# Weight and node-feature loads moved from a separate setup phase into the edge-ordering phase, with SBUF allocation reordered

A Trainium2 kernel in raw Bass, reviewed for correctness before it was run.

## The reference

~~~python
import numpy as np
import jax
import jax.numpy as jnp
def _softmax(x, axis=-1):
    return jax.nn.softmax(x, axis=axis)
def _gelu(x):
    return jax.nn.gelu(x, approximate=True)
def _silu(x):
    return jax.nn.silu(x)
def _sigmoid(x):
    return jax.nn.sigmoid(x)
def _layernorm(x, axis=-1, eps=1e-05):
    m = jnp.mean(x, axis=axis, keepdims=True)
    v = jnp.var(x, axis=axis, keepdims=True)
    return (x - m) / jnp.sqrt(v + eps)
def _scatter_add(tgt, idx, src, axis=0):
    return tgt.at[idx].add(src)
def _segment_sum(src, seg, n):
    return jax.ops.segment_sum(src, seg, n)
kernel_name = 'mk_gnn_preln_d4_gnn_r16_62891c'
def setup_inputs(seed: int=0):
    np.random.seed(seed)
    _w = jnp.asarray
    def _rec_inputs():
        import jax
        import jax.numpy as jnp
        _gk = jax.random.key(seed)
        x = -0.000202 + 1 * jax.random.normal(jax.random.fold_in(_gk, 1), (3125, 128), jnp.float32)
        src = jax.random.randint(jax.random.fold_in(_gk, 2), (100000,), 0, 3125, jnp.int32)
        dst = jnp.minimum((3125 * jax.random.uniform(jax.random.fold_in(_gk, 3), (100000,)) ** 2.0).astype(jnp.int32), 49999)
        _o = jnp.argsort(dst, stable=True)
        src = src[_o]
        dst = dst[_o]
        edge_attr_64 = -7.08334e-05 + 0.999895 * jax.random.normal(jax.random.fold_in(_gk, 11), (100000, 64), jnp.float32)
        edge_type_16 = jax.random.randint(jax.random.fold_in(_gk, 14), (100000,), 0, 16, jnp.int32)
        return (x, src, dst, edge_attr_64, edge_type_16)
    x, src, dst, edge_attr_64, edge_type_16 = _rec_inputs()
    def _L0_gnn_setup():
        import jax, jax.numpy as jnp
        import numpy as np
        N, E = (3125, 37500)
        NODE_DIM, EDGE_DIM, MSG_DIM = (128, 64, 128)
        key = jax.random.key(seed)
        ks = jax.random.split(key, 8)
        s = 0.05
        return {'node_features': jax.random.normal(ks[0], (N, NODE_DIM), jnp.float32), 'edge_features': jax.random.normal(ks[1], (E, EDGE_DIM), jnp.float32), 'edge_index': jax.random.randint(ks[2], (2, E), 0, N, jnp.int32), 'We1': jax.random.normal(ks[3], (2 * NODE_DIM + EDGE_DIM, 32), jnp.float32) * s, 'be1': jnp.zeros((32,), jnp.float32), 'We2': jax.random.normal(ks[4], (32, MSG_DIM), jnp.float32) * s, 'be2': jnp.zeros((MSG_DIM,), jnp.float32), 'Wn1': jax.random.normal(ks[5], (NODE_DIM + MSG_DIM, 64), jnp.float32) * s, 'bn1': jnp.zeros((64,), jnp.float32), 'Wn2': jax.random.normal(ks[6], (64, MSG_DIM), jnp.float32) * s, 'bn2': jnp.zeros((MSG_DIM,), jnp.float32)}
    _L0_gnn_all = _L0_gnn_setup()
    _L0_gnn_in = {k: v for k, v in _L0_gnn_all.items() if k in ('We1', 'be1', 'We2', 'be2', 'Wn1', 'bn1', 'Wn2', 'bn2')}
    del _L0_gnn_all
    def _L1_gnn_setup():
        import jax, jax.numpy as jnp
        import numpy as np
        N_NODES = 3125
        ELU_ALPHA = 0.2
        def _elu(v, alpha):
            return jnp.where(v > 0, v, alpha * jnp.expm1(v))
        key = jax.random.key(seed)
        k1, k2, k3, k4, k5 = jax.random.split(key, 5)
        fin, H, F = (128, 4, 32)
        E = 100000
        return {'x': jax.random.normal(k1, (N_NODES, fin), dtype=jnp.float32), 'W': jax.random.normal(k2, (fin, H * F), dtype=jnp.float32) * (1.414 / np.sqrt(fin)), 'a_src': jax.random.normal(k3, (H, F), dtype=jnp.float32) * 0.1, 'a_tgt': jax.random.normal(k4, (H, F), dtype=jnp.float32) * 0.1, 'edge_index': jax.random.randint(k5, (E, 2), 0, N_NODES, dtype=jnp.int64)}
    _L1_gnn_all = _L1_gnn_setup()
    _L1_gnn_in = {k: v for k, v in _L1_gnn_all.items() if k in ('W', 'a_src', 'a_tgt')}
    del _L1_gnn_all
    def _L2_gnn_setup():
        import jax, jax.numpy as jnp
        import numpy as np
        N = 3125
        E = 100000
        IN_C = 128
        OUT_C = 128
        HEADS = 8
        HFD = OUT_C // HEADS
        NEG_SLOPE = 0.2
        key = jax.random.key(seed)
        k1, k2, k3, k4, k5 = jax.random.split(key, 5)
        node_feats = jax.random.normal(k1, (N, IN_C), dtype=jnp.float32)
        edge_index = jax.random.randint(k2, (2, E), 0, N, dtype=jnp.int64)
        W = jax.random.normal(k3, (OUT_C, IN_C), dtype=jnp.float32) * (1.0 / np.sqrt(IN_C))
        a_left = jax.random.normal(k4, (HFD, HEADS), dtype=jnp.float32) * 0.1
        a_right = jax.random.normal(k5, (HFD, HEADS), dtype=jnp.float32) * 0.1
        bias = jnp.zeros((OUT_C,), dtype=jnp.float32)
        return {'node_feats': node_feats, 'edge_index': edge_index, 'W': W, 'a_left': a_left, 'a_right': a_right, 'bias': bias}
    _L2_gnn_all = _L2_gnn_setup()
    _L2_gnn_in = {k: v for k, v in _L2_gnn_all.items() if k in ('W', 'a_left', 'a_right', 'bias')}
    del _L2_gnn_all
    def _L3_gnn_setup():
        import jax, jax.numpy as jnp
        import numpy as np
        N_NODES = 6250
        N_EDGES = 37500
        D_IN = 128
        D_OUT = 128
        N_REL = 16
        N_BASES = 8
        key = jax.random.key(seed)
        ks = jax.random.split(key, 6)
        x = jax.random.normal(ks[0], (N_NODES, D_IN), dtype=jnp.float32)
        edge_index = jax.random.randint(ks[1], (2, N_EDGES), 0, N_NODES, dtype=jnp.int64)
        edge_type = jax.random.randint(ks[2], (N_EDGES,), 0, N_REL, dtype=jnp.int64)
        b_lim = float(np.sqrt(6.0 / (D_IN + D_OUT)))
        c_lim = float(np.sqrt(6.0 / (N_REL + N_BASES)))
        w_lim = float(np.sqrt(6.0 / (D_IN + D_OUT)))
        bases = jax.random.uniform(ks[3], (N_BASES, D_IN, D_OUT), jnp.float32, -b_lim, b_lim)
        coefficients = jax.random.uniform(ks[4], (N_REL, N_BASES), jnp.float32, -c_lim, c_lim)
        w_self = jax.random.uniform(ks[5], (D_OUT, D_IN), jnp.float32, -w_lim, w_lim)
        return {'x': x, 'edge_index': edge_index, 'edge_type': edge_type, 'bases': bases, 'coefficients': coefficients, 'w_self': w_self}
    _L3_gnn_all = _L3_gnn_setup()
    _L3_gnn_in = {k: v for k, v in _L3_gnn_all.items() if k in ('bases', 'coefficients', 'w_self')}
    del _L3_gnn_all
    return {'x': x, 'src': src, 'dst': dst, 'edge_attr_64': edge_attr_64, 'edge_type_16': edge_type_16, 'L0_gnn_We1': _L0_gnn_in['We1'], 'L0_gnn_be1': _L0_gnn_in['be1'], 'L0_gnn_We2': _L0_gnn_in['We2'], 'L0_gnn_be2': _L0_gnn_in['be2'], 'L0_gnn_Wn1': _L0_gnn_in['Wn1'], 'L0_gnn_bn1': _L0_gnn_in['bn1'], 'L0_gnn_Wn2': _L0_gnn_in['Wn2'], 'L0_gnn_bn2': _L0_gnn_in['bn2'], 'L1_gnn_W': _L1_gnn_in['W'], 'L1_gnn_a_src': _L1_gnn_in['a_src'], 'L1_gnn_a_tgt': _L1_gnn_in['a_tgt'], 'L2_gnn_W': _L2_gnn_in['W'], 'L2_gnn_a_left': _L2_gnn_in['a_left'], 'L2_gnn_a_right': _L2_gnn_in['a_right'], 'L2_gnn_bias': _L2_gnn_in['bias'], 'L3_gnn_bases': _L3_gnn_in['bases'], 'L3_gnn_coefficients': _L3_gnn_in['coefficients'], 'L3_gnn_w_self': _L3_gnn_in['w_self']}
def reference(x, src, dst, edge_attr_64, edge_type_16, L0_gnn_We1, L0_gnn_be1, L0_gnn_We2, L0_gnn_be2, L0_gnn_Wn1, L0_gnn_bn1, L0_gnn_Wn2, L0_gnn_bn2, L1_gnn_W, L1_gnn_a_src, L1_gnn_a_tgt, L2_gnn_W, L2_gnn_a_left, L2_gnn_a_right, L2_gnn_bias, L3_gnn_bases, L3_gnn_coefficients, L3_gnn_w_self):
    import jax
    import jax.numpy as jnp
    def _L0_gnn_ref(node_features, edge_features, edge_index, We1, be1, We2, be2, Wn1, bn1, Wn2, bn2):
        import jax, jax.numpy as jnp
        import numpy as np
        N, E = (3125, 37500)
        NODE_DIM, EDGE_DIM, MSG_DIM = (128, 64, 128)
        src, dst = (edge_index[0], edge_index[1])
        src_f = node_features[src]
        dst_f = node_features[dst]
        edge_in = jnp.concatenate([src_f, dst_f, edge_features], axis=1)
        h = jax.nn.relu(edge_in @ We1 + be1)
        edge_msg = jax.nn.relu(h @ We2 + be2)
        node_in = jnp.concatenate([dst_f, edge_msg], axis=1)
        h2 = jax.nn.relu(node_in @ Wn1 + bn1)
        node_msg = jax.nn.relu(h2 @ Wn2 + bn2)
        agg = jax.ops.segment_sum(node_msg, dst, num_segments=node_features.shape[0])
        return node_features + agg
    def _L1_gnn_ref(x, W, a_src, a_tgt, edge_index):
        import jax, jax.numpy as jnp
        import numpy as np
        N_NODES = 3125
        ELU_ALPHA = 0.2
        def _elu(v, alpha):
            return jnp.where(v > 0, v, alpha * jnp.expm1(v))
        N = x.shape[0]
        H, F = a_src.shape
        xp = (x @ W).reshape(N, H, F)
        s_src = jnp.einsum('nhf,hf->nh', xp, a_src)
        s_tgt = jnp.einsum('nhf,hf->nh', xp, a_tgt)
        src = edge_index[:, 0]
        tgt = edge_index[:, 1]
        e = _elu(s_src[src] + s_tgt[tgt], ELU_ALPHA)
        m = jax.ops.segment_max(e, tgt, num_segments=N)
        m = jnp.where(jnp.isfinite(m), m, 0.0)
        ex = jnp.exp(e - m[tgt])
        denom = jax.ops.segment_sum(ex, tgt, num_segments=N)
        alpha = ex / denom[tgt]
        msg = alpha[:, :, None] * xp[src]
        out = jax.ops.segment_sum(msg, tgt, num_segments=N)
        return out.reshape(N, H * F)
    def _L2_gnn_ref(node_feats, edge_index, W, a_left, a_right, bias):
        import jax, jax.numpy as jnp
        import numpy as np
        N = 3125
        E = 100000
        IN_C = 128
        OUT_C = 128
        HEADS = 8
        HFD = OUT_C // HEADS
        NEG_SLOPE = 0.2
        n = node_feats.shape[0]
        emb = (node_feats @ W.T).reshape(n, HEADS, HFD)
        left = jnp.einsum('nhc,ch->nh', emb, a_left)
        right = jnp.einsum('nhc,ch->nh', emb, a_right)
        src = edge_index[0]
        dst = edge_index[1]
        e = left[src] + right[dst]
        e = jnp.where(e >= 0, e, NEG_SLOPE * e)
        w = jnp.exp(e)
        denom = jax.ops.segment_sum(w, dst, num_segments=n)
        attn = w / denom[dst]
        msg = emb[src] * attn[:, :, None]
        out = jax.ops.segment_sum(msg, dst, num_segments=n)
        out = out.reshape(n, HEADS * HFD) + bias
        return out
    def _L3_gnn_ref(x, edge_index, edge_type, bases, coefficients, w_self):
        import jax, jax.numpy as jnp
        import numpy as np
        N_NODES = 6250
        N_EDGES = 37500
        D_IN = 128
        D_OUT = 128
        N_REL = 16
        N_BASES = 8
        out = x @ w_self.T
        weights = jnp.einsum('rb,bio->rio', coefficients, bases)
        row, col = (edge_index[0], edge_index[1])
        xc = x[col]
        n_rel = weights.shape[0]
        msg = jnp.zeros((xc.shape[0], w_self.shape[0]), dtype=x.dtype)
        for r in range(n_rel):
            sel = (edge_type == r)[:, None]
            msg = msg + jnp.where(sel, xc @ weights[r], jnp.zeros((), x.dtype))
        out = out.at[row].add(msg)
        return out
    edge_index = jnp.stack([src, dst])
    edge_index_t = jnp.stack([src, dst], axis=1)
    h = jnp.maximum(_layernorm(x, axis=-1), 0.0)
    x = x + _L0_gnn_ref(h, edge_attr_64, edge_index, L0_gnn_We1, L0_gnn_be1, L0_gnn_We2, L0_gnn_be2, L0_gnn_Wn1, L0_gnn_bn1, L0_gnn_Wn2, L0_gnn_bn2)
    h = jnp.maximum(_layernorm(x, axis=-1), 0.0)
    x = x + _L1_gnn_ref(h, L1_gnn_W, L1_gnn_a_src, L1_gnn_a_tgt, edge_index_t)
    h = jnp.maximum(_layernorm(x, axis=-1), 0.0)
    x = x + _L2_gnn_ref(h, edge_index, L2_gnn_W, L2_gnn_a_left, L2_gnn_a_right, L2_gnn_bias)
    h = jnp.maximum(_layernorm(x, axis=-1), 0.0)
    x = x + _L3_gnn_ref(h, edge_index, edge_type_16, L3_gnn_bases, L3_gnn_coefficients, L3_gnn_w_self)
    return x
_drawn_inputs = setup_inputs
def setup_inputs(seed=0):
    import zlib
    import numpy as np
    out = dict(_drawn_inputs(seed))
    spreads = {'L0_gnn_be1': (0.0, 0.8),
     'L0_gnn_be2': (0.0, 0.1),
     'L0_gnn_bn1': (0.0, 0.1),
     'L0_gnn_bn2': (0.0, 0.1),
     'L2_gnn_bias': (0.0, 0.432)}
    factors = {'edge_attr_64': 8.0,
     'L1_gnn_a_src': 4.37,
     'L1_gnn_a_tgt': 8.0,
     'L2_gnn_a_left': 8.0,
     'L2_gnn_a_right': 8.0}
    for name, (base, spread) in spreads.items():
        noise = np.random.default_rng([zlib.crc32(name.encode()), seed]).standard_normal(out[name].shape)
        drawn = base * np.exp(spread * noise) if base else spread * noise
        out[name] = jnp.asarray(drawn.astype(out[name].dtype))
    for name, factor in factors.items():
        out[name] = (out[name] * factor).astype(out[name].dtype)
    return out
~~~

## The kernel before

This version passed the check below.

Parts that the change does not touch are left out, as marked.

~~~python
from contextlib import ExitStack
import concourse.bass as bass
from concourse import mybir
ALU = mybir.AluOpType
ACT = mybir.ActivationFunctionType
AX = mybir.AxisListType
F32 = mybir.dt.float32
I32 = mybir.dt.int32
BF16 = mybir.dt.bfloat16
F16 = mybir.dt.float16
P = 128
N_NODES = 3125
N_BINS = -(-N_NODES // P)
N_ROWS = N_BINS * P
FULL = N_NODES // P
LAST = N_NODES - FULL * P
D = 128
N_EDGES = 100000
SORT_P = 125
SORT_J = N_EDGES // SORT_P
TILES = 4
BLOCK = TILES * P
N_BLOCKS = (N_EDGES + N_BINS * (BLOCK - 1)) // BLOCK
UNROLL = 10
N_BLOCKS = -(-N_BLOCKS // UNROLL) * UNROLL
N_POS = N_BLOCKS * BLOCK
EDGE_D = 64
N_REL, N_BASES = 16, 8
HID1, HID2 = 32, 64
IN_D = EDGE_D + HID1
EPS = 1e-5
BIG = 1e30
DW = 4
SW = 2
# ... lines 35 to 52 left out
class Chain:
    def __init__(self, eng, sem):
        self.eng, self.sem, self.n = eng, sem, 0
    def do(self, ins):
        self.n += 1
        ins.then_inc(self.sem, 1)
        self.eng.wait_ge(self.sem, self.n)
class Core:
    def __init__(self, nc, tag):
        self.nc, self.tag, self.ctx, self.taken = nc, tag, ExitStack(), []
    def __enter__(self):
        return self
    def __exit__(self, kind, *a):
        if kind is None:
# ... lines 67 to 69 left out
    def sb(self, name, shape, dt=F32):
        return self.ctx.enter_context(self.nc.sbuf_tensor(f"{self.tag}_{name}", shape, dt))
    def ps(self, name, shape=(P, 512)):
        return self.ctx.enter_context(self.nc.psum_tensor(f"{self.tag}_ps_{name}", list(shape), F32))
    def sem(self, name):
        self.taken.append(self.nc.alloc_semaphore(name=f"{self.tag}_s_{name}"))
        return self.taken[-1]
    def sems(self, name, n):
        return [self.sem(f"{name}{i}") for i in range(n)]
    def block(self):
        return self.ctx.enter_context(self.nc.Block())
def constants(nc, g):
    with Core(nc, "con") as c:
        s_c = c.sem("c")
        block = c.block()
        @block.gpsimd
        def _(gp):
            ch = Chain(gp, s_c)
            ch.do(gp.memset(g.ident[:], 0.0))
            ch.do(gp.affine_select(out=g.ident[:], in_=g.ident[:], compare_op=ALU.not_equal, fill=1.0,
                                   base=0, pattern=[[-1, P]], channel_multiplier=1))
            ch.do(gp.memset(g.ones[:], 1.0))
            ch.do(gp.affine_select(out=g.earlier[:], in_=g.ones[:], compare_op=ALU.is_gt, fill=0.0,
                                   base=0, pattern=[[1, P]], channel_multiplier=-1))
            ch.do(gp.iota(g.iota[:], pattern=[[1, P]], base=1, channel_multiplier=0,
                          allow_small_or_imprecise_dtypes=True))
            ch.do(gp.iota(g.iota_blocks[:], pattern=[[1, N_BLOCKS]], base=0, channel_multiplier=0,
                          allow_small_or_imprecise_dtypes=True))
def setup(nc, g, args):
    with Core(nc, "set") as c:
        s_w, s_x, s_z = c.sem("w"), c.sem("x"), c.sem("z")
        block = c.block()
        loads = [
            (g.we1_src[:], args["We1"][0:D, :]), (g.we1_dst[:], args["We1"][D:2 * D, :]),
            (g.we1_row[0:EDGE_D, :], args["We1"][2 * D:2 * D + EDGE_D, :]), (g.we2[:], args["We2"]),
            (g.wn1_dst[:], args["Wn1"][0:D, :]), (g.wn1_msg[:], args["Wn1"][D:2 * D, :]),
            (g.wn2b[0:64, :], args["Wn2"]), (g.wn2b[64:65, :], args["bn2"].unsqueeze(0)),
            (g.be2[:], args["be2"].unsqueeze(1)),
            (g.bias0[:, 0:HID2], args["bn1"].partition_broadcast(P)),
            (g.bias0[:, HID2:IN_D], args["be1"].partition_broadcast(P)),
            (g.w1[:], args["W1"]), (g.w2[:], args["W2"]),
            (g.a1[:, 0, :], args["a_src"].rearrange("h f -> (h f)").partition_broadcast(P)),
            (g.a1[:, 1, :], args["a_tgt"].rearrange("h f -> (h f)").partition_broadcast(P)),
            (g.a2[:, 0, :], args["a_left"].rearrange("c h -> (c h)").partition_broadcast(P)),
            (g.a2[:, 1, :], args["a_right"].rearrange("c h -> (c h)").partition_broadcast(P)),
            (g.bias2[:], args["bias"].partition_broadcast(P)),
            (g.w_self[:], args["w_self"]),
            (g.X[:, 0:FULL, :], args["x"][0:FULL * P, :].rearrange("(a b) f -> b a f", b=P)),
        ]
        @block.vector
        def _(v):
            v.memset(g.X[:, FULL, :], 0.0).then_inc(s_z, 1)
            v.tensor_copy(g.we1_row[EDGE_D:IN_D, :], g.ident[EDGE_D:IN_D, EDGE_D:IN_D]).then_inc(s_z, 1)
        @block.sync
        def _(sp):
            for dst, src in loads:
                sp.dma_start(dst, src).then_inc(s_w, 16)
            sp.wait_ge(s_z, 2)
            sp.dma_start(g.X[0:LAST, FULL, :], args["x"][FULL * P:N_NODES, :]).then_inc(s_x, 16)
            sp.wait_ge(s_w, 16 * len(loads))
            sp.wait_ge(s_x, 16)
def bin_numbers(v, ch, sort, key_i):
    ch.do(v.tensor_single_scalar(sort.bin_i[:], key_i[:], P.bit_length() - 1, ALU.logical_shift_right))
    ch.do(v.tensor_copy(sort.bin_f[:], sort.bin_i[:]))
def bin_counts(v, ch, sort):
    for a in range(N_BINS):
        ins = v.tensor_scalar(sort.in_bin[:, a, :], sort.bin_f[:], float(a), 0.0, ALU.is_equal, ALU.add,
                              accum_out=sort.counts[:, a:a + 1])
    ch.do(ins)
def bin_ranks(v, ch, sort):
    for a in range(N_BINS):
        ins = v.tensor_tensor_scan(sort.rank[:, a, :], sort.in_bin[:, a, :], sort.in_bin[:, a, :], 0.0,
                                   ALU.add, ALU.max)
    ch.do(ins)
def block_tables(v, ch, g, sort, turn, bins_i, bins_f, starts):
    s_row, s_col, s_past, s_tab = turn
    total = sort.p_total[:, 0:N_BINS]
    ch.do(v.tensor_single_scalar(sort.upto[:], total, float(BLOCK - 1), ALU.add))
    ch.do(v.tensor_copy(sort.blocks_i[:], sort.upto[:]))
    ch.do(v.tensor_single_scalar(sort.blocks_i[:], sort.blocks_i[:], BLOCK.bit_length() - 1,
                                 ALU.logical_shift_right))
    ch.do(v.tensor_copy(sort.blocks[:], sort.blocks_i[:]))
    ch.do(v.tensor_tensor_scan(sort.upto[:], sort.blocks[:], sort.blocks[:], 0.0, ALU.add, ALU.max))
    ch.do(v.scalar_tensor_tensor(sort.step[:], sort.blocks[:], float(-BLOCK), total, ALU.mult, ALU.add))
    v.sem_inc(s_row, 1)
    ch.do(v.tensor_tensor(sort.base[:], sort.upto[:], sort.blocks[:], ALU.subtract))
    ch.do(v.tensor_scalar(sort.base[:], sort.base[:], float(BLOCK), -1.0, ALU.mult, ALU.add))
    ch.do(v.tensor_tensor(sort.base[0:SORT_P, :], sort.base[0:SORT_P, :], sort.p_before[0:SORT_P, 0:N_BINS],
# ... lines 158 to 168 left out
    if starts is None:
        return
    ch.do(v.scalar_tensor_tensor(starts[:], g.iota_blocks[:], float(BLOCK), sort.p_tab[:, 0:N_BLOCKS],
                                 ALU.mult, ALU.add))
# ... lines 173 to 175 left out
def table_products(pe, g, sort, turn):
    s_row, s_col, s_past, s_tab = turn
    pe.wait_ge(s_row, 1)
    pe.transpose(sort.p_total[0:N_BINS, P:2 * P], sort.upto[:], g.ident[:])
    pe.transpose(sort.p_total[0:N_BINS, 2 * P:3 * P], sort.step[:], g.ident[:]).then_inc(s_col, 1)
    pe.wait_ge(s_past, 1)
    pe.matmul(sort.p_before[:, P:P + N_BLOCKS], g.ones[0:N_BINS, :], sort.past[:, 0, :], start=True, stop=True)
    pe.matmul(sort.p_tab[:, 0:N_BLOCKS], g.ones[0:N_BINS, :], sort.past[:, 1, :],
              start=True, stop=True).then_inc(s_tab, 1)
HALVES = [slice(n * SORT_J // 2, (n + 1) * SORT_J // 2) for n in range(2)]
PICKS = 4
def positions(v, ch, sort, pos_i, s_pick, s_pos):
    for a in range(N_BINS):
        if a >= PICKS:
            v.wait_ge(s_pos, a - PICKS + 1)
        v.scalar_tensor_tensor(sort.pick[:, a % PICKS, :], sort.rank[:, a, :], sort.base[0:SORT_P, a:a + 1],
                               sort.in_bin[:, a, :], ALU.add, ALU.mult).then_inc(s_pick, 1)
    v.wait_ge(s_pos, N_BINS)
    for n, half in enumerate(HALVES):
        ch.do(v.tensor_copy(pos_i[:, half], sort.p_pos[n][0:SORT_P, 0:SORT_J // 2]))
def sum_bins(pe, g, sort, s_pick, s_pos):
    for a in range(N_BINS):
        pe.wait_ge(s_pick, a + 1)
        for n, half in enumerate(HALVES):
            mm = pe.matmul(sort.p_pos[n][0:SORT_P, 0:SORT_J // 2], g.ident[0:SORT_P, 0:SORT_P],
                           sort.pick[:, a % PICKS, half], start=(a == 0), stop=(a == N_BINS - 1))
        mm.then_inc(s_pos, 1)
def as_blocks(rec_dram):
    return rec_dram.rearrange("(k p t) w -> p k (t w)", p=P, t=TILES)
def order_edges(nc, g, args, edges_dram, rec_d_dram):
    with Core(nc, "ord") as c:
        sort = Shared()
        src_i, dst_i, type_i = (c.sb(n, [SORT_P, SORT_J], I32) for n in ("src_i", "dst_i", "type_i"))
        next_i = c.sb("next_i", [SORT_P, 1], I32)
        next_f = c.sb("next_f", [SORT_P, 1])
        sort.bin_i = c.sb("bin_i", [SORT_P, SORT_J], I32)
        sort.bin_f, sort.hot = c.sb("bin_f", [SORT_P, SORT_J], BF16), c.sb("hot", [SORT_P, SORT_J])
        sort.in_bin = c.sb("in_bin", [SORT_P, N_BINS, SORT_J], BF16)
        sort.p_pos = [c.ps(f"pos{n}") for n in range(2)]
        pos_i = c.sb("pos_i", [SORT_P, SORT_J], I32)
        sort.rank = c.sb("rank", [SORT_P, N_BINS, SORT_J], F16)
        sort.pick = c.sb("pick", [SORT_P, PICKS, SORT_J])
        sort.counts = c.sb("counts", [SORT_P, N_BINS + 1])
        sort.blocks_i = c.sb("blocks_i", [P, N_BINS], I32)
        sort.blocks, sort.upto, sort.base, sort.step = (
            c.sb(n, [P, N_BINS]) for n in ("blocks", "upto", "base", "step"))
        sort.past, sort.none = c.sb("past", [N_BINS, 2, N_BLOCKS]), c.sb("none", [P, N_BLOCKS])
        sort.cols = c.sb("cols", [N_BINS, 2])
        bins_f, bins_sf = (c.sb(n, [P, N_BLOCKS]) for n in ("bins_f", "bins_sf"))
        down = c.sb("down", [SORT_P, 1])
        recs = c.sb("recs", [SORT_P, SORT_J, DW], I32)
        dst_f, id_f = (recs[:, :, w].bitcast(F32) for w in (1, 3))
        bases, coef = c.sb("bases", [D, N_BASES, D]), c.sb("coef", [P, N_REL * N_BASES])
        part = c.sb("part", [D, 4, D])
        sort.p_before, sort.p_total, sort.p_tab = c.ps("before"), c.ps("total"), c.ps("tab")
        s_in, s_z, s_v, s_cnt, s_mm, s_flag, s_recs, s_out, s_emp, s_em, s_done, s_sc, s_id, s_vu, s_w, s_wall, \
            s_pick, s_pos, s_upick, s_upos = (
                c.sem(n) for n in "in z v cnt mm flag recs out emp em done sc id vu w wall pick pos upick upos".split())
        turns = [c.sems(f"turn{n}", 4) for n in range(2)]
        block = c.block()
        by_edge = "(p j) -> p j"
        @block.sync
        def _(sp):
            for tile, key in ((dst_i, "dst"), (src_i, "src"), (type_i, "type")):
                sp.dma_start(tile[:], args[key].rearrange(by_edge, p=SORT_P)).then_inc(s_in, 16)
            sp.wait_ge(s_z, 1)
            sp.dma_start(next_i[0:SORT_P - 1, :],
                         args["dst"].rearrange(by_edge, p=SORT_P)[1:SORT_P, 0:1],
                         allow_slow_non_contiguous=True).then_inc(s_in, 16)
            sp.dma_start(bases[:], args["bases"].rearrange("b i o -> i b o")).then_inc(s_w, 16)
            sp.dma_start(coef[:], args["coefficients"].rearrange("r b -> (r b)").partition_broadcast(P)
                         ).then_inc(s_w, 16)
            sp.wait_ge(s_recs, 1)
            sp.dma_start(edges_dram.rearrange("(p j) w -> p (j w)", p=SORT_P),
                         recs[:].rearrange("p j w -> p (j w)")).then_inc(s_out, 16)
            sp.wait_ge(s_emp, 4)
            sp.dma_start(as_blocks(g.rec_s_dram), g.rec_s[:].rearrange("p (k t) w -> p k (t w)", t=TILES)
                         ).then_inc(s_em, 16)
            sp.dma_start(as_blocks(rec_d_dram), g.rec_d[:].rearrange("p (k t) w -> p k (t w)", t=TILES)
                         ).then_inc(s_em, 16)
            sp.wait_ge(s_out, 16)
            sp.wait_ge(s_em, 32)
            sp.wait_ge(s_flag, 1)
            unsorted = sp.value_load(g.unsorted[0:1, 0:1], min_val=0, max_val=1)
            with sp.If(unsorted > 0):
                sp.wait_ge(s_sc, 16 * SORT_J)
        @block.vector
        def _(v):
            ch = Chain(v, s_v)
            v.memset(next_i[:], N_NODES).then_inc(s_z, 1)
            v.wait_ge(s_in, 64)
            ch.do(v.tensor_copy(next_f[:], next_i[:]))
            ch.do(v.tensor_copy(recs[:, :, 0], src_i[:]))
            ch.do(v.tensor_copy(dst_f, dst_i[:]))
            v.wait_ge(s_id, 1)
            ch.do(v.tensor_copy(id_f, pos_i[:]))
            ch.do(v.tensor_copy(recs[:, :, 2], pos_i[:]))
            v.sem_inc(s_recs, 1)
            ch.do(v.tensor_tensor(sort.hot[:, 0:SORT_J - 1], dst_f[:, 0:SORT_J - 1], dst_f[:, 1:SORT_J], ALU.is_gt))
            ch.do(v.tensor_tensor(sort.hot[:, SORT_J - 1:SORT_J], dst_f[:, SORT_J - 1:SORT_J], next_f[:], ALU.is_gt))
            ch.do(v.tensor_reduce(down[:], sort.hot[:], AX.X, ALU.max))
            bin_numbers(v, ch, sort, dst_i)
            bin_counts(v, ch, sort)
            ch.do(v.tensor_copy(sort.counts[:, N_BINS:N_BINS + 1], down[:]))
            v.sem_inc(s_cnt, 1)
            v.wait_ge(s_mm, 2)
            block_tables(v, ch, g, sort, turns[0], g.bin_d, bins_f, g.first)
            ch.do(v.tensor_scalar(g.shift[:], bins_f[:], float(-P), 1.0, ALU.mult, ALU.add))
            ch.do(v.tensor_single_scalar(sort.none[:], g.first[:], float(N_EDGES - BLOCK), ALU.min))
            ch.do(v.tensor_copy(g.start[:], sort.none[0:1, :]))
            ch.do(v.tensor_single_scalar(g.unsorted[:], sort.p_total[0:1, N_BINS:N_BINS + 1], 1.0, ALU.min))
            v.sem_inc(s_flag, 1)
            unsorted = v.value_load(g.unsorted[0:1, 0:1], min_val=0, max_val=1)
            with v.If(unsorted > 0):
                s_u = Chain(v, s_vu)
                bin_ranks(v, s_u, sort)
                positions(v, s_u, sort, pos_i, s_upick, s_upos)
                v.wait_ge(s_out, 16)
                s_u.do(v.memset(recs[:, :, 3:4].bitcast(F32), float(2 * N_POS)))
                v.sem_inc(s_done, 1)
            ch.do(v.tensor_copy(sort.hot[:], type_i[:]))
# ... lines 297 to 322 left out
        def _(gp):
# ... lines 324 to 330 left out
            ch = Chain(gp, s_wall)
            gp.wait_ge(s_w, 32)
            wide = [D, 4, D]
            per_base = coef[:].rearrange("p (r b) -> p r b", b=N_BASES)
# ... lines 335 to 344 left out
            with gp.If(unsorted > 0):
                gp.wait_ge(s_done, 1)
                gp.wait_ge(s_em, 32)
                for j in range(SORT_J):
                    gp.indirect_dma_start(rec_d_dram, bass.IndirectOffsetOnAxis(pos_i[:, j:j + 1], axis=0),
                                          recs[:, j, :], None).then_inc(s_sc, 16)
SCATTER = {"mlp": (0, N_BLOCKS), "n1": (N_BLOCKS, 270), "att1": (270, 625), "n2": (625, 680), "n3": (680, SORT_J)}
def scatter_by_source(gp, g, phase, s_sc):
# ... lines 353 to 371 left out
def node_phase(nc, g, layer, tables):
    with Core(nc, f"n{layer}") as c:
# ... lines 374 to 393 left out
        def _(act):
            act.wait_ge(s_var, 1)
            act.activation(g.std[:], g.var[:], ACT.Sqrt).then_inc(s_std, 1)
            for n, bins in enumerate(groups):
                act.wait_ge(s_t, n + 1)
                act.copy(ht[:, bins[0] * P:(bins[-1] + 1) * P],
                         p_t[n % 2][:, 0:len(bins) * P]).then_inc(s_tc, 1)
            if layer == 3:
                for a in range(N_BINS):
# ... lines 403 to 409 left out
        def _(pe):
            if layer in (2, 3):
                pe.transpose(p_m[3][:, 0:D], (g.w2 if layer == 2 else g.w_self)[:], g.ident[:]).then_inc(s_w, 1)
            pe.wait_ge(s_h, 1)
            for n, bins in enumerate(groups):
                if n >= 2:
                    pe.wait_ge(s_tc, n - 1)
                for a in bins:
                    mm = pe.transpose(p_t[n % 2][:, (a - bins[0]) * P:(a - bins[0] + 1) * P],
                                      g.H[:, a, :], g.ident[:])
                mm.then_inc(s_t, 1)
            if layer in (2, 3):
                pe.wait_ge(s_wc, 1)
            n_m = 0
            for a in range(N_BINS):
                pe.wait_ge(s_tc, a // 4 + 1)
                lhs = ht[:, a * P:(a + 1) * P]
                def out(width, parts):
# ... lines 428 to 437 left out
                    for at, w in parts:
                        mm = pe.matmul(bank[:, at:at + w.shape[-1]], lhs, w, start=True, stop=True)
                    mm.then_inc(s_m, 1)
                    n_m += 1
                if layer == 0:
# ... lines 443 to 452 left out
        def _(v):
            ch = Chain(v, s_v)
            if layer in (2, 3):
                v.wait_ge(s_w, 1)
                v.tensor_copy(wt[:], p_m[3][:, 0:D]).then_inc(s_wc, 1)
            layer_norm(v, ch, g, c, s_var, s_std, None)
            v.sem_inc(s_h, 1)
            if layer == 0:
                for a in range(N_BINS):
                    v.wait_ge(s_m, a + 1)
                    v.tensor_copy(stage[:, a, :], p_m[a % 4][:, 0:32])
                    v.tensor_tensor(g.dst0[:, a, :], p_m[a % 4][:, 32:P], g.bias0[:], ALU.add).then_inc(s_mc, 1)
                v.wait_ge(s_mc, N_BINS)
                ch.do(v.tensor_tensor(g.X[:], g.X[:], g.H[:], ALU.add))
# ... lines 467 to 503 left out
        def _(sp):
            if layer == 3:
# ... lines 506 to 510 left out
                for n in range(ring):
                    sp.wait_ge(s_out[n], 16 * len(range(n, N_BINS, ring)))
            else:
                sp.wait_ge(s_tab, 1)
                src = stage[:] if layer == 0 else stage[:].rearrange("p a h f -> p a (h f)")
                sp.dma_start(tables.rearrange("(a n) f -> n a f", a=N_BINS), src).then_inc(s_row, 16)
                sp.wait_ge(s_row, 16)
            if layer:
# ... lines 519 to 523 left out
def rec_f(rec, k):
    return rec[:, bass.ds(k * TILES, TILES), 1:2].bitcast(F32).broadcast_to([P, TILES, P])
def ge(eng, sem, value):
    if isinstance(value, int) and value <= 0:
        return
    eng.wait_ge(sem, value)
def tick(eng, sem):
    eng.sem_inc(sem, 1)
def gather_stages(act, gp, rec, words, index, rows, tables, s_ix, s_g, s_tick, s_free):
# ... lines 533 to 546 left out
    return lay, gather
def edge_mlp(nc, g, edge_attr, edges_dram, rec_d_dram):
    with Core(nc, "mlp") as c:
        hot = [c.sb(f"hot{b}", [P, TILES, P]) for b in range(UNROLL)]
# ... lines 551 to 573 left out
        def _(gp):
            for b in range(2):
                gp.memset(h2[b][EDGE_D:EDGE_D + 1, :], 1.0).then_inc(s_init, 1)
                gp.wait_ge(s_init, b + 1)
            gp.memset(g.acc[:, :, 0:D], 0.0).then_inc(s_init, 1)
            unsorted = gp.value_load(g.unsorted[0:1, 0:1], min_val=0, max_val=1)
            def gather_edges(k, q, b):
# ... lines 581 to 615 left out
        def _(act):
# ... lines 617 to 625 left out
            def turned(k, q, b):
                act.wait_ge(s_turn, k + 1)
                ge(act, s_h1, k - 1)
                act.copy(hot_t[b % 2][:], p_hot[:])
                act.copy(row_t[b % 2][:], p_row[0:IN_D, :]).then_inc(s_turned, 1)
            def h1_relu(k, q, b):
                act.wait_ge(s_h1, k + 1)
                ge(act, s_em, k - 1)
                act.activation(h1[b % 2][:], p_h[b % 2][HID2:HID2 + HID1, :], ACT.Relu).then_inc(s_h1r, 1)
            def em_relu(k, q, b):
                act.wait_ge(s_em, k + 1)
                ge(act, s_h2, k - 1)
                act.activation(em[b % 2][:], p_em[:], ACT.Relu, bias=g.be2[:]).then_inc(s_emr, 1)
            def h2_relu(k, q, b):
                act.wait_ge(s_h2, k + 1)
                ge(act, s_nm, k - 1)
                act.activation(h2[b % 2][0:HID2, :], p_h[b % 2][0:HID2, :], ACT.Relu).then_inc(s_h2r, 1)
            pipeline(act, [(0, lay_both), (3, turned), (5, h2_relu), (4, h1_relu), (4, em_relu)])
        @block.tensor
        def _(pe):
            pe.wait_ge(s_init, 3)
            def turn(k, q, b):
# ... lines 648 to 654 left out
                for t in range(TILES):
                    mm = pe.transpose(p_row[0:IN_D, t * P:(t + 1) * P], row[b][:, t, :], g.ident[:])
                mm.then_inc(s_turn, 1)
            def mm_h1(k, q, b):
                ge(pe, s_h2r, k - 1)
# ... lines 660 to 665 left out
            def mm_em(k, q, b):
                ge(pe, s_emr, k)
                pe.wait_ge(s_h1r, k + 1)
                tick(pe, s_tick)
                pe.matmul(p_em[:], g.we2[:], h1[b % 2][:], start=True, stop=True).then_inc(s_em, 1)
            def mm_h2(k, q, b):
                pe.wait_ge(s_emr, k + 1)
# ... lines 673 to 675 left out
            def mm_nm(k, q, b):
# ... lines 677 to 679 left out
                for t in range(TILES):
                    mm = pe.matmul(p_nm[:, t * P:(t + 1) * P], h2[b % 2][:, t * P:(t + 1) * P], g.wn2b[:],
                                   start=True, stop=True)
                mm.then_inc(s_nm, 1)
            def mm_sum(k, q, b):
                ge(pe, s_acc, k)
                pe.wait_ge(s_nmr, k + 1)
                for t in range(TILES):
                    mm = pe.matmul(p_sum[:, 0:D], hot[b][:, t, :], nm[b % 2][:, t, :],
                                   start=(t == 0), stop=(t == TILES - 1))
                mm.then_inc(s_sum, 1)
            pipeline(pe, [(1, turn), (3, mm_h2), (2, mm_h1), (4, mm_sum), (2, mm_em), (3, mm_nm)])
        @block.vector
        def _(v):
# ... lines 694 to 707 left out
            def bring_dst(k, q, b):
                ge(v, s_h1, k - (UNROLL - 1))
                a = bin_register(v, g.bin_d, k, s_tick)
                v.tensor_copy(dst[b][:].unsqueeze(1), g.dst0[:, bass.ds(a, 1), :]).then_inc(s_dst, 1)
            def nm_relu(k, q, b):
                v.wait_ge(s_nm, k + 1)
# ... lines 714 to 720 left out
def add_sum(v, g, bin_of, p_sum, width, ring, s_sum, s_acc, s_tick):
    def fn(k, q, b):
# ... lines 723 to 726 left out
        there = g.acc[:, bass.ds(a, 1), 0:width]
        v.tensor_tensor(there, there, bank[:, 0:width].unsqueeze(1), ALU.add).then_inc(s_acc, 1)
    return fn
def finish(nc, g, layer, out=None):
    with Core(nc, f"f{layer}") as c:
# ... lines 732 to 755 left out
        if out is not None:
            @block.sync
            def _(sp):
                sp.wait_ge(s_v, n_done[0])
                sp.dma_start(out[0:FULL * P, :].rearrange("(a b) f -> b a f", b=P), g.X[:, 0:FULL, :]).then_inc(s_o, 16)
                sp.dma_start(out[FULL * P:N_NODES, :], g.X[0:LAST, FULL, :]).then_inc(s_o, 16)
                sp.wait_ge(s_o, 32)
n_done = [0]
def relation_sum(nc, g):
    with Core(nc, "rel") as c:
# ... lines 766 to 774 left out
        def _(gp):
            gp.memset(g.acc[:, :, 0:D], 0.0).then_inc(s_init, 1)
            pipeline(gp, [(0, gather_stages(None, gp, *io)[1])])
        @block.scalar
# ... lines 779 to 781 left out
        def _(pe):
            def mm_sum(k, q, b):
# ... lines 784 to 786 left out
                for t in range(TILES):
                    mm = pe.matmul(p_sum[b % 2][:, 0:D], hot[b][:, t, :], row[b][:, t, :],
                                   start=(t == 0), stop=(t == TILES - 1))
                mm.then_inc(s_sum, 1)
            pipeline(pe, [(0, mm_sum)])
        @block.vector
# ... lines 793 to 799 left out
def segment_max(nc, g, staged):
    HEADS, W = 4, 132
    with Core(nc, "max") as c:
# ... lines 803 to 817 left out
        def _(gp):
            gp.memset(g.top[:], -BIG).then_inc(s_init, 1)
            pipeline(gp, [(0, gather_stages(None, gp, *io)[1])])
        @block.sync
# ... lines 822 to 833 left out
        def _(act):
            lay = gather_stages(act, None, *io)[0]
            def make_mask(k, q, b):
                act.wait_ge(s_turn, k + 1)
                ge(act, s_red, HEADS * (k - 1))
                act.activation(mask[b % 2][:], p_hot[b % 2][:], ACT.Copy, scale=BIG, bias=-BIG).then_inc(s_mask, 1)
            pipeline(act, [(0, lay), (2, make_mask)])
        @block.tensor
        def _(pe):
            def turn(k, q, b):
                ge(pe, s_mask, k - 1)
                pe.wait_ge(s_hot, k + 1)
                for t in range(TILES):
                    mm = pe.transpose(p_hot[b % 2][:, t * P:(t + 1) * P], hot[b][:, t, :], g.ident[:])
                mm.then_inc(s_turn, 1)
            def spread(k, q, b):
                pe.wait_ge(s_g[b], 16 * TILES * (q + 1))
                for h in range(HEADS):
                    ge(pe, s_red, HEADS * (k - 1) + h + 1)
                    for t in range(TILES):
                        at = h * 33 + 32
                        mm = pe.transpose(p_s[h][:, t * P:(t + 1) * P],
                                          row[b][:, t, at:at + 1].broadcast_to([P, P]), g.ident[:])
                    mm.then_inc(s_all, 1)
            pipeline(pe, [(1, turn), (2, spread)])
        @block.vector
        def _(v):
# ... lines 861 to 865 left out
            def reduce(k, q, b):
                v.wait_ge(s_mask, k + 1)
                ge(v, s_top, k - (UNROLL - 1))
                for h in range(HEADS):
# ... lines 870 to 872 left out
                    v.tensor_tensor_reduce(out=junk[:, h, :], in0=mask[b % 2][:], in1=p_s[h][:], scale=1.0,
                                           scalar=-BIG, op0=ALU.add, op1=ALU.max,
                                           accum_out=top[b][:, h:h + 1]).then_inc(s_red, 1)
            def keep_top(k, q, b):
                v.wait_ge(s_red, HEADS * (k + 1))
                ge(v, s_top, k)
                a = bin_register(v, g.bin_d, k, s_tick)
                there = g.top[:, bass.ds(a, 1), :]
                v.tensor_tensor(there, there, top[b][:].unsqueeze(1), ALU.max).then_inc(s_top, 1)
            pipeline(v, [(0, make_hot), (2, reduce), (3, keep_top)])
def target_terms(nc, g):
    H = 4
# ... lines 885 to 903 left out
def attention_sum(nc, g, layer, staged):
    heads = 4 if layer == 1 else 8
    f = D // heads
    W = heads * (f + 1)
    T = 2 * heads if layer == 1 else heads
    with Core(nc, f"att{layer}") as c:
# ... lines 910 to 932 left out
        def _(gp):
            gp.memset(g.acc[:, :, 0:W], 0.0).then_inc(s_init, 1)
            if layer == 2:
                pipeline(gp, [(0, gather_stages(None, gp, *io)[1])])
# ... lines 937 to 948 left out
        def _(act):
            lay = gather_stages(act, None, *io)[0]
            def bring_tgt(k, q, b):
                ge(act, s_t, k - (UNROLL - 1))
                a = bin_register(act, g.bin_d, k, s_tick)
                act.copy(tgt[b][:].unsqueeze(1), g.tgt[:, bass.ds(a, 1), 0:T]).then_inc(s_tgt, 1)
            def turned(k, q, b):
                act.wait_ge(s_turn, k + 1)
# ... lines 957 to 971 left out
        def _(pe):
            def turn(k, q, b):
                ge(pe, s_turned, k - 1)
                pe.wait_ge(s_hot, k + 1)
                for t in range(TILES):
                    mm = pe.transpose(p_hot[b % 2][:, t * P:(t + 1) * P], hot[b][:, t, :], g.ident[:])
                mm.then_inc(s_turn, 1)
            def take(k, q, b):
                ge(pe, s_read, k - 1)
                pe.wait_ge(s_turned, k + 1)
                pe.wait_ge(s_tgt, k + 1)
                for t in range(TILES):
                    mm = pe.matmul(p_t[b % 2][:, t * T:(t + 1) * T], hot_t[b % 2][:, t * P:(t + 1) * P],
                                   tgt[b][:], start=True, stop=True)
                mm.then_inc(s_t, 1)
            def mm_sum(k, q, b):
                ge(pe, s_acc, k - 1)
                pe.wait_ge(s_msg, k + 1)
                for t in range(TILES):
                    mm = pe.matmul(p_sum[b % 2][:, 0:W], hot[b][:, t, :], flat[b][:, t, :],
                                   start=(t == 0), stop=(t == TILES - 1))
                mm.then_inc(s_sum, 1)
            pipeline(pe, [(3, take), (1, turn), (5 if layer == 2 else 7, mm_sum)])
        @block.vector
        def _(v):
# ... lines 997 to 1027 left out
            def message(k, q, b):
                v.wait_ge(s_wgt, k + 1)
                v.tensor_copy(row[b][:, :, :, f], wgt[b][:])
                for t in range(TILES):
                    ins = v.tensor_tensor(row[b][:, t, :, 0:f], row[b][:, t, :, 0:f],
                                          wgt[b][:, t, :].unsqueeze(2).broadcast_to([P, heads, f]), ALU.mult)
                ins.then_inc(s_msg, 1)
            add = add_sum(v, g, g.bin_d, p_sum, W, 2, s_sum, s_acc, s_tick)
            if layer == 1:
                pipeline(v, [(3, score), (4, scale), (0, make_hot), (3, cut), (4, elu), (6, message), (8, add),
                             (4, less_most)])
            else:
                pipeline(v, [(0, make_hot), (3, score), (4, message), (6, add)])
def graph_layers(nc, args, out):
    g = Shared()
    with ExitStack() as ctx:
        def sb(name, shape, dt=F32):
            return ctx.enter_context(nc.sbuf_tensor(name, shape, dt))
        def dram(name, shape, dt=F32):
            return nc.dram_tensor(name, shape, dt).ap()
        g.ident, g.ones, g.earlier = sb("ident", [P, P]), sb("ones", [P, P]), sb("earlier", [P, P])
        g.iota, g.iota_blocks = sb("iota", [P, P]), sb("iota_blocks", [P, N_BLOCKS])
        g.rec_d, g.rec_s = sb("rec_d", [P, N_POS // P, DW], I32), sb("rec_s", [P, N_POS // P, SW], I32)
        g.bin_d, g.bin_s = sb("bin_d", [1, N_BLOCKS], I32), sb("bin_s", [1, N_BLOCKS], I32)
        rec_d_dram, g.rec_s_dram = dram("rec_d_dram", [N_POS, DW], I32), dram("rec_s_dram", [N_POS, SW], I32)
        g.recs_s, g.pos_s = sb("recs_s", [SORT_P, SORT_J, SW], I32), sb("pos_s", [SORT_P, SORT_J], I32)
        g.start, g.unsorted = sb("start", [1, N_BLOCKS], I32), sb("unsorted", [1, 1], I32)
        g.first, g.shift = sb("first", [P, N_BLOCKS]), sb("shift", [P, N_BLOCKS])
        g.wall = sb("wall", [D, N_REL, D])
        edges_dram = dram("edges_dram", [N_EDGES, DW], I32)
        constants(nc, g)
        order_edges(nc, g, args, edges_dram, rec_d_dram)
        g.X, g.H, g.TMP = (sb(n, [P, N_BINS, D]) for n in ("X", "H", "TMP"))
        g.mu, g.var, g.std = (sb(n, [P, N_BINS]) for n in ("mu", "var", "std"))
        g.acc = sb("acc", [P, N_BINS, 136])
        g.den, g.tgt, g.top = sb("den", [P, N_BINS, 8]), sb("tgt", [P, N_BINS, 8]), sb("top", [P, N_BINS, 4])
        g.we1_src, g.we1_dst = sb("we1_src", [D, HID1]), sb("we1_dst", [D, HID1])
        g.we1_row = sb("we1_row", [IN_D, HID1])
        g.we2, g.wn1_dst, g.wn1_msg = sb("we2", [32, D]), sb("wn1_dst", [D, 64]), sb("wn1_msg", [D, 64])
        g.wn2b, g.be2, g.bias0 = sb("wn2b", [65, D]), sb("be2", [P, 1]), sb("bias0", [P, 96])
        g.w1, g.w2, g.w_self = sb("w1", [D, D]), sb("w2", [D, D]), sb("w_self", [D, D])
        g.a1, g.a2, g.bias2 = sb("a1", [P, 2, D]), sb("a2", [P, 2, D]), sb("bias2", [P, D])
        g.dst0 = sb("dst0", [P, N_BINS, 96])
        g.tab0, g.tab1, g.tab2 = dram("tab0", [N_ROWS, 32]), dram("tab1", [N_ROWS, 132]), dram("tab2", [N_ROWS, 136])
        g.tab3 = dram("tab3", [N_ROWS * N_REL, D])
        staged = dram("staged", [N_BLOCKS, P, TILES * 132])
        setup(nc, g, args)
        node_phase(nc, g, 0, g.tab0)
        edge_mlp(nc, g, args["edge_attr"], edges_dram, rec_d_dram)
        finish(nc, g, 0)
        node_phase(nc, g, 1, g.tab1)
        segment_max(nc, g, staged)
        target_terms(nc, g)
        attention_sum(nc, g, 1, staged)
        finish(nc, g, 1)
        node_phase(nc, g, 2, g.tab2)
        attention_sum(nc, g, 2, None)
        finish(nc, g, 2)
        node_phase(nc, g, 3, g.tab3)
        relation_sum(nc, g)
        finish(nc, g, 3, out)
_INS = {
    "x": "x", "src": "src", "dst": "dst", "edge_attr": "edge_attr_64", "type": "edge_type_16",
    "We1": "L0_gnn_We1", "be1": "L0_gnn_be1", "We2": "L0_gnn_We2", "be2": "L0_gnn_be2",
    "Wn1": "L0_gnn_Wn1", "bn1": "L0_gnn_bn1", "Wn2": "L0_gnn_Wn2", "bn2": "L0_gnn_bn2",
    "W1": "L1_gnn_W", "a_src": "L1_gnn_a_src", "a_tgt": "L1_gnn_a_tgt",
    "W2": "L2_gnn_W", "a_left": "L2_gnn_a_left", "a_right": "L2_gnn_a_right", "bias": "L2_gnn_bias",
    "bases": "L3_gnn_bases", "coefficients": "L3_gnn_coefficients", "w_self": "L3_gnn_w_self",
}
def kernel(**inputs):
    import numpy as _np
    import concourse.bacc as _bacc
    from concourse import mybir as _mybir
    from concourse.bass_utils import run_bass_kernel_spmd as _run
    nc = _bacc.Bacc("TRN2", target_bir_lowering=False, num_devices=1)
    arrays, args = {}, {}
    for short, name in _INS.items():
        a = _np.ascontiguousarray(inputs[name])
        arrays[f"in_{name}"] = a
        args[short] = nc.dram_tensor(f"in_{name}", a.shape, _mybir.dt.from_np(a.dtype), kind="ExternalInput").ap()
    out = nc.dram_tensor("out_x", (N_NODES, D), F32, kind="ExternalOutput").ap()
    graph_layers(nc, args, out)
    r = _run(nc, [arrays], core_ids=[0])
    return r.results[0]["out_x"]
~~~

## The change

The separate `setup` phase did little except wait on DMAs that load the weights and the node features. The change issues those loads on the sync queue inside `order_edges`, where the edge sort on the other engines can hide their latency. To allow this, `g.X` and all weight tiles are allocated before `order_edges`. The zero fill of the last `X` bin and the identity rows of `we1_row` move to the head of the vector program there. One new semaphore, `s_node`, counts the loads, and the sync engine waits for it before the phase ends.

~~~diff
--- before.py
+++ after.py
@@ -94,41 +94,26 @@
             ch.do(gp.iota(g.iota[:], pattern=[[1, P]], base=1, channel_multiplier=0,
                           allow_small_or_imprecise_dtypes=True))
             ch.do(gp.iota(g.iota_blocks[:], pattern=[[1, N_BLOCKS]], base=0, channel_multiplier=0,
                           allow_small_or_imprecise_dtypes=True))
-def setup(nc, g, args):
-    with Core(nc, "set") as c:
-        s_w, s_x, s_z = c.sem("w"), c.sem("x"), c.sem("z")
-        block = c.block()
-        loads = [
-            (g.we1_src[:], args["We1"][0:D, :]), (g.we1_dst[:], args["We1"][D:2 * D, :]),
-            (g.we1_row[0:EDGE_D, :], args["We1"][2 * D:2 * D + EDGE_D, :]), (g.we2[:], args["We2"]),
-            (g.wn1_dst[:], args["Wn1"][0:D, :]), (g.wn1_msg[:], args["Wn1"][D:2 * D, :]),
-            (g.wn2b[0:64, :], args["Wn2"]), (g.wn2b[64:65, :], args["bn2"].unsqueeze(0)),
-            (g.be2[:], args["be2"].unsqueeze(1)),
-            (g.bias0[:, 0:HID2], args["bn1"].partition_broadcast(P)),
-            (g.bias0[:, HID2:IN_D], args["be1"].partition_broadcast(P)),
-            (g.w1[:], args["W1"]), (g.w2[:], args["W2"]),
-            (g.a1[:, 0, :], args["a_src"].rearrange("h f -> (h f)").partition_broadcast(P)),
-            (g.a1[:, 1, :], args["a_tgt"].rearrange("h f -> (h f)").partition_broadcast(P)),
-            (g.a2[:, 0, :], args["a_left"].rearrange("c h -> (c h)").partition_broadcast(P)),
-            (g.a2[:, 1, :], args["a_right"].rearrange("c h -> (c h)").partition_broadcast(P)),
-            (g.bias2[:], args["bias"].partition_broadcast(P)),
-            (g.w_self[:], args["w_self"]),
-            (g.X[:, 0:FULL, :], args["x"][0:FULL * P, :].rearrange("(a b) f -> b a f", b=P)),
-        ]
-        @block.vector
-        def _(v):
-            v.memset(g.X[:, FULL, :], 0.0).then_inc(s_z, 1)
-            v.tensor_copy(g.we1_row[EDGE_D:IN_D, :], g.ident[EDGE_D:IN_D, EDGE_D:IN_D]).then_inc(s_z, 1)
-        @block.sync
-        def _(sp):
-            for dst, src in loads:
-                sp.dma_start(dst, src).then_inc(s_w, 16)
-            sp.wait_ge(s_z, 2)
-            sp.dma_start(g.X[0:LAST, FULL, :], args["x"][FULL * P:N_NODES, :]).then_inc(s_x, 16)
-            sp.wait_ge(s_w, 16 * len(loads))
-            sp.wait_ge(s_x, 16)
+def weight_loads(g, args):
+    return [
+        (g.we1_src[:], args["We1"][0:D, :]), (g.we1_dst[:], args["We1"][D:2 * D, :]),
+        (g.we1_row[0:EDGE_D, :], args["We1"][2 * D:2 * D + EDGE_D, :]), (g.we2[:], args["We2"]),
+        (g.wn1_dst[:], args["Wn1"][0:D, :]), (g.wn1_msg[:], args["Wn1"][D:2 * D, :]),
+        (g.wn2b[0:64, :], args["Wn2"]), (g.wn2b[64:65, :], args["bn2"].unsqueeze(0)),
+        (g.be2[:], args["be2"].unsqueeze(1)),
+        (g.bias0[:, 0:HID2], args["bn1"].partition_broadcast(P)),
+        (g.bias0[:, HID2:IN_D], args["be1"].partition_broadcast(P)),
+        (g.w1[:], args["W1"]), (g.w2[:], args["W2"]),
+        (g.a1[:, 0, :], args["a_src"].rearrange("h f -> (h f)").partition_broadcast(P)),
+        (g.a1[:, 1, :], args["a_tgt"].rearrange("h f -> (h f)").partition_broadcast(P)),
+        (g.a2[:, 0, :], args["a_left"].rearrange("c h -> (c h)").partition_broadcast(P)),
+        (g.a2[:, 1, :], args["a_right"].rearrange("c h -> (c h)").partition_broadcast(P)),
+        (g.bias2[:], args["bias"].partition_broadcast(P)),
+        (g.w_self[:], args["w_self"]),
+        (g.X[:, 0:FULL, :], args["x"][0:FULL * P, :].rearrange("(a b) f -> b a f", b=P)),
+    ]
 def bin_numbers(v, ch, sort, key_i):
     ch.do(v.tensor_single_scalar(sort.bin_i[:], key_i[:], P.bit_length() - 1, ALU.logical_shift_right))
     ch.do(v.tensor_copy(sort.bin_f[:], sort.bin_i[:]))
 def bin_counts(v, ch, sort):
@@ -228,24 +213,29 @@
         bases, coef = c.sb("bases", [D, N_BASES, D]), c.sb("coef", [P, N_REL * N_BASES])
         part = c.sb("part", [D, 4, D])
         sort.p_before, sort.p_total, sort.p_tab = c.ps("before"), c.ps("total"), c.ps("tab")
         s_in, s_z, s_v, s_cnt, s_mm, s_flag, s_recs, s_out, s_emp, s_em, s_done, s_sc, s_id, s_vu, s_w, s_wall, \
-            s_pick, s_pos, s_upick, s_upos = (
-                c.sem(n) for n in "in z v cnt mm flag recs out emp em done sc id vu w wall pick pos upick upos".split())
+            s_pick, s_pos, s_upick, s_upos, s_node = (
+                c.sem(n) for n in
+                "in z v cnt mm flag recs out emp em done sc id vu w wall pick pos upick upos node".split())
         turns = [c.sems(f"turn{n}", 4) for n in range(2)]
         block = c.block()
         by_edge = "(p j) -> p j"
         @block.sync
         def _(sp):
+            loads = weight_loads(g, args)
             for tile, key in ((dst_i, "dst"), (src_i, "src"), (type_i, "type")):
                 sp.dma_start(tile[:], args[key].rearrange(by_edge, p=SORT_P)).then_inc(s_in, 16)
-            sp.wait_ge(s_z, 1)
+            sp.wait_ge(s_z, 3)
             sp.dma_start(next_i[0:SORT_P - 1, :],
                          args["dst"].rearrange(by_edge, p=SORT_P)[1:SORT_P, 0:1],
                          allow_slow_non_contiguous=True).then_inc(s_in, 16)
             sp.dma_start(bases[:], args["bases"].rearrange("b i o -> i b o")).then_inc(s_w, 16)
             sp.dma_start(coef[:], args["coefficients"].rearrange("r b -> (r b)").partition_broadcast(P)
                          ).then_inc(s_w, 16)
+            for tile, array in loads:
+                sp.dma_start(tile, array).then_inc(s_node, 16)
+            sp.dma_start(g.X[0:LAST, FULL, :], args["x"][FULL * P:N_NODES, :]).then_inc(s_node, 16)
             sp.wait_ge(s_recs, 1)
             sp.dma_start(edges_dram.rearrange("(p j) w -> p (j w)", p=SORT_P),
                          recs[:].rearrange("p j w -> p (j w)")).then_inc(s_out, 16)
             sp.wait_ge(s_emp, 4)
@@ -254,16 +244,19 @@
             sp.dma_start(as_blocks(rec_d_dram), g.rec_d[:].rearrange("p (k t) w -> p k (t w)", t=TILES)
                          ).then_inc(s_em, 16)
             sp.wait_ge(s_out, 16)
             sp.wait_ge(s_em, 32)
+            sp.wait_ge(s_node, 16 * (len(loads) + 1))
             sp.wait_ge(s_flag, 1)
             unsorted = sp.value_load(g.unsorted[0:1, 0:1], min_val=0, max_val=1)
             with sp.If(unsorted > 0):
                 sp.wait_ge(s_sc, 16 * SORT_J)
         @block.vector
         def _(v):
             ch = Chain(v, s_v)
             v.memset(next_i[:], N_NODES).then_inc(s_z, 1)
+            v.memset(g.X[:, FULL, :], 0.0).then_inc(s_z, 1)
+            v.tensor_copy(g.we1_row[EDGE_D:IN_D, :], g.ident[EDGE_D:IN_D, EDGE_D:IN_D]).then_inc(s_z, 1)
             v.wait_ge(s_in, 64)
             ch.do(v.tensor_copy(next_f[:], next_i[:]))
             ch.do(v.tensor_copy(recs[:, :, 0], src_i[:]))
             ch.do(v.tensor_copy(dst_f, dst_i[:]))
@@ -1054,25 +1047,25 @@
         g.start, g.unsorted = sb("start", [1, N_BLOCKS], I32), sb("unsorted", [1, 1], I32)
         g.first, g.shift = sb("first", [P, N_BLOCKS]), sb("shift", [P, N_BLOCKS])
         g.wall = sb("wall", [D, N_REL, D])
         edges_dram = dram("edges_dram", [N_EDGES, DW], I32)
-        constants(nc, g)
-        order_edges(nc, g, args, edges_dram, rec_d_dram)
-        g.X, g.H, g.TMP = (sb(n, [P, N_BINS, D]) for n in ("X", "H", "TMP"))
-        g.mu, g.var, g.std = (sb(n, [P, N_BINS]) for n in ("mu", "var", "std"))
-        g.acc = sb("acc", [P, N_BINS, 136])
-        g.den, g.tgt, g.top = sb("den", [P, N_BINS, 8]), sb("tgt", [P, N_BINS, 8]), sb("top", [P, N_BINS, 4])
+        g.X = sb("X", [P, N_BINS, D])
         g.we1_src, g.we1_dst = sb("we1_src", [D, HID1]), sb("we1_dst", [D, HID1])
         g.we1_row = sb("we1_row", [IN_D, HID1])
         g.we2, g.wn1_dst, g.wn1_msg = sb("we2", [32, D]), sb("wn1_dst", [D, 64]), sb("wn1_msg", [D, 64])
         g.wn2b, g.be2, g.bias0 = sb("wn2b", [65, D]), sb("be2", [P, 1]), sb("bias0", [P, 96])
         g.w1, g.w2, g.w_self = sb("w1", [D, D]), sb("w2", [D, D]), sb("w_self", [D, D])
         g.a1, g.a2, g.bias2 = sb("a1", [P, 2, D]), sb("a2", [P, 2, D]), sb("bias2", [P, D])
+        constants(nc, g)
+        order_edges(nc, g, args, edges_dram, rec_d_dram)
+        g.H, g.TMP = sb("H", [P, N_BINS, D]), sb("TMP", [P, N_BINS, D])
+        g.mu, g.var, g.std = (sb(n, [P, N_BINS]) for n in ("mu", "var", "std"))
+        g.acc = sb("acc", [P, N_BINS, 136])
+        g.den, g.tgt, g.top = sb("den", [P, N_BINS, 8]), sb("tgt", [P, N_BINS, 8]), sb("top", [P, N_BINS, 4])
         g.dst0 = sb("dst0", [P, N_BINS, 96])
         g.tab0, g.tab1, g.tab2 = dram("tab0", [N_ROWS, 32]), dram("tab1", [N_ROWS, 132]), dram("tab2", [N_ROWS, 136])
         g.tab3 = dram("tab3", [N_ROWS * N_REL, D])
         staged = dram("staged", [N_BLOCKS, P, TILES * 132])
-        setup(nc, g, args)
         node_phase(nc, g, 0, g.tab0)
         edge_mlp(nc, g, args["edge_attr"], edges_dram, rec_d_dram)
         finish(nc, g, 0)
         node_phase(nc, g, 1, g.tab1)
~~~

## The check

The check is the build for the chip, then a run in the instruction-level simulator with its race detector on. The run must end, and the outputs must be finite and agree with the reference within bounds. The ways it can end:

A. it passes
B. a data race: two accesses to the same memory (SBUF, PSUM or DRAM) that nothing orders, a PSUM bank conflict among them
C. a semaphore race: a wait that different increments can meet, or an increment or clear that is not ordered with a wait and can change what the wait sees
D. deadlock or hang: instructions wait on each other for ever, whether the build finds the cycle, the simulator stops, or the run times out
E. NaN or inf turns up in an output or on the way
F. wrong values: finite, but they differ from the reference by more than the check allows
G. a read of memory that was never written or still holds another tile's data, or an access out of bounds
H. the build refuses the kernel: no space, an operand or instruction that the hardware rules do not allow, or a check of the builder such as low-precision accumulation
I. the chip stops the program with an error

## The review, before the run

**SBUF space (least trusted).** `X` and the weights used to reuse the memory of the sort's temporaries. They are now live at the same time, so bytes per partition have to be counted, with small tiles rounded up to 32 bytes.
- Already persistent: `ident`/`ones`/`earlier`/`iota` 2048, `rec_d` 14080, `rec_s` 7040, `recs_s` plus `pos_s` 9600, `wall` 8192. The block tables, starts and flags add about 5.4 K. Sum about 46.4 K.
- New during the sort: `X` 25·128·4 = 12800 and the weights about 6.4 K. Sum about 19.2 K.
- Sort locals: `in_bin` and `rank` 40000 each, `pick` and `recs` 12800 each, three key tiles 9600. `bin_i`, `hot` and `pos_i` take 3200 each, `bin_f` 1600, and `bases`, `coef` and `part` 6656. The small tables add about 5.3 K. Sum about 138.4 K.
- Total about 204,000 bytes.

The Trainium skill's SBUF page gives 224 KiB active and about 208 KiB usable after the descriptor scratch, that is 212,992 bytes. It fits with about 9 KB spare. It would not fit in 192 KiB. Later phases hold the same persistent set as before, so they are no larger.

**`s_z`.** It has three increments, all from vector: `next_i`, the `X` tail and `we1_row`. The only wait shown is now `sp.wait_ge(s_z, 3)`, which needs all three. Vector issues them before its first wait, `v.wait_ge(s_in, 64)`, so sync and vector cannot block each other. `s_in` still receives 3·16 + 16 = 64.

**`s_node`.** `weight_loads` returns 20 pairs. With the `X` tail there are 21 DMAs and 336 increments. The wait `sp.wait_ge(s_node, 16 * (len(loads) + 1))` is 336, so it passes only when every load has landed. No other DMA uses `s_node`. `s_w` keeps its two DMAs and the wait for 32. The unpacking has 21 names on both sides.

**Write order on `X` and `we1_row`.** The memset of `g.X[:, FULL, :]` precedes the DMA into `g.X[0:LAST, FULL, :]` through the `s_z` wait. The bulk DMA covers bins 0 to 23 only, so it is disjoint. The identity copy writes partitions 64–95 of `we1_row` and its load writes 0–63. The tail rows 53–127 keep the zeros.

**Reads of `ident`.** `constants` is still called first and its block closes before `order_edges`, so the vector copy reads a finished identity.

**Hand-over to `node_phase(0)`.** Sync waits for `s_node` and `s_z` before its part of the block ends. The old `setup` relied on the same block end to pass DMA-written data to the other engines. Removing the extra block exposes nothing new. Previously the `X` loads wrote over the sort's old memory directly after that same boundary. Now `H` and `TMP` reuse the memory there, with the same ordering.

**Hang.** The loads are issued before `sp.wait_ge(s_recs, 1)` and wait on nothing further themselves. `s_recs` depends on vector, which depends on `s_in` and `s_id`, and neither depends on the new DMAs. The `s_node` wait comes before the `s_flag` wait and needs only DMA completion. In the unsorted branch, gpsimd waits on `s_done` and `s_em`, and sync triggers the `s_em` DMAs before the new wait.

**Definitions.** Every tile named in `weight_loads` (`we1_*`, `we2`, `wn1_*`, `wn2b`, `be2`, `bias0`, `w1`, `w2`, `w_self`, `a1`, `a2`, `bias2`, `X`) is allocated above the `order_edges` call. The DMA shapes and access patterns are unchanged from `setup`. The loop name `tile` is reused harmlessly.

**PSUM and numerics.** No bank, matmul or dtype changes. The values loaded are the same.

Remaining doubt is the allocator's exact limit and the left-out lines of `order_edges`, if they touch `s_z`.

A 88%, B 2%, C 2%, D 1%, E 0.5%, F 1%, G 1%, H 4%, I 0.5%.

Forecast: A.

## The result

The version passed the check.

## Which parts matter

Each of these was run through the same check:

- the change without its part at lines 248 to 248 (from `sp.wait_ge(s_recs, 1)`) of the kernel before: deadlocked ("DeadlockException: Deadlock detected! / simulate(): machine quiescent with 5 timeline(s) still parked — deadlock: /   core 0 I-109: parked on SemWait { wait: SyncWait { sync_type: semaphore, id: 120, ant_name: Some("ord_s_node"), wait_mode: sem_ge_imm, wait_value: Some(336), wait_reg: None }, receive_overhead_ns: 0 }")

## Why

**Completion of the loads.** Sync issues the 20 pairs from `weight_loads`, then the DMA into `g.X[0:LAST, FULL, :]`, each with `.then_inc(s_node, 16)`. That is 21 · 16 = 336 increments. Later in the same stream, after the waits on `s_out` and `s_em` and before the one on `s_flag`, stands `sp.wait_ge(s_node, 16 * (len(loads) + 1))`. The DMA page of the Trainium skill says only the full count means that a transfer's data has landed. Here the threshold is the total of every DMA on the semaphore, so a later load cannot make up for an unfinished one.

The run with a part left out bears on this wait. Without the inserted issues, the wait stays in the sync stream and no instruction before or after it raises `s_node`. The run then deadlocked on "ord_s_node" with "wait_value: Some(336)". Sync is the waiter; the 21 DMAs ahead of it would have been the only source of increments. The message mentions five parked timelines but prints only this one, so what held the others is not shown.

A total one DMA too high would hang in the same way (not run). A total one DMA too low would be a wait that different increments can meet (not run).

**The tail bin of `X` and `we1_row`.** `LAST` is 3125 − 24 · 128 = 53. Vector zeroes all 128 rows of bin 24, and a DMA then writes rows 0 to 52 of that bin. The wait on `s_z` was raised from 1 to 3, and vector's three increments are `next_i`, the memset and the identity copy. The DMA therefore follows the memset. Had the wait stayed at 1, it could pass on `next_i` alone, and memset and DMA would write the same rows unordered (not run). The bulk load covers bins 0 to 23. The weight load of `we1_row` covers partitions 0–63 and the copy 64–95, so neither pair overlaps.

**The order of calls.** `ident` is written by `constants`, whose block comes before `order_edges`. Vector's new copy reads a finished identity. The new tiles are allocated above both calls, so they are live alongside the sort's locals and share no bytes with them. Before the change, `X` came after the sort and was free to take the sort's released space.

**No circular wait.** Vector makes its three `s_z` increments before `v.wait_ge(s_in, 64)`. Sync needs all three before the fourth `s_in` DMA, and then `s_in` reaches 64. An identity copy placed after the `s_in` wait would have closed a cycle: vector waiting for sync's fourth DMA, sync waiting for vector's third increment (not run).

**Space.** The tiles printed add up to about 46,300 bytes per partition persistent, 19,200 moved up and 138,400 of sort locals, about 204,000. The usable size on the skill's SBUF page is about 212,992. The build accepted it. How much was left by the allocator's own count is not shown.

**Not settled.** No run isolates the raised `s_z` threshold, the order of allocation or the `s_node` wait. Whether the change saves time is not shown either.

## On a chip

A simulator pass says nothing of the time gained: the Trainium skill's DMA page says all DMAs share the same 16 engines and interleave, so the loads may slow the sort's own transfers. How much of their latency the sort hides on a chip rests on nothing shown.

## The review in hindsight

The forecast was right. The step that decided it was counting the new semaphore: "With the `X` tail there are 21 DMAs and 336 increments." The deadlock message prints the same 336, and the left-out run shows that the wait is not met without those DMAs; the code shows no other source. The other deciding step was to add up the SBUF tiles with both sets live at once, which addressed the likeliest way the moved allocations could have been refused; the build then accepted them.

The check of `s_z` was also sound: it tied the threshold of 3 to the memset that must come before the tail DMA. One step rests on less than it sounds: "Removing the extra block exposes nothing new" was inferred from the old `setup` relying on the same block end, since the lines that close a block are not printed. The pass agrees with it.

## What to carry to other kernels

When loads are moved from a phase of their own into an earlier phase, recount every semaphore that gained an increment, and check that each wait asks for the total of the increments it must follow; a wait whose increments are missing hangs, as the left-out run showed. Check that a fill of the same bytes is finished before the load is issued, and that the fill's signal comes before its engine's own wait for transfers which that queue issues after the fill. Add up the SBUF bytes at the new peak, since moved tiles no longer reuse the space of the earlier phase.
